# A change to a kernel

A Trainium2 kernel in raw Bass. Each change is traced through the code before it is run; then its result is given, and at the end why.

## The inputs

From the reference program:

~~~python
kernel_name = 'mk_adj_preln_d1_adj_256_ce24c2'
_drawn_inputs = setup_inputs
def setup_inputs(seed: int = 0):
    np.random.seed(seed)
    _w = jnp.asarray
    def _rec_inputs():
        import jax
        import jax.numpy as jnp
        _gk = jax.random.key(seed)
        x = -0.000929 + 1 * jax.random.normal(jax.random.fold_in(_gk, 1), (8192, 256), jnp.float32)
        _a = jax.random.bernoulli(jax.random.fold_in(_gk, 2), 0.000488281, (8192, 8192))
        adj = _a.astype(jnp.int32)
        return x, adj
    x, adj = _rec_inputs()
    def _L0_gnn_setup():
        import jax, jax.numpy as jnp
        import numpy as np
        N, IN_F, H, D = (4096, 256, 4, 64)
        NEG_SLOPE = 0.2
        key = jax.random.key(seed)
        ks = jax.random.split(key, 8)
        s_w = 1.0 / np.sqrt(H * D)
        s_u = 1.0
        return {'inputs': jax.random.normal(ks[0], (N, IN_F), jnp.float32), 'adj_mat': jax.random.randint(ks[1], (N, N), 0, 2, jnp.int32), 'weight': jax.random.normal(ks[2], (IN_F, H * D), jnp.float32) * s_w, 'weight_u': jax.random.normal(ks[3], (H, D, 1), jnp.float32) * s_u, 'weight_v': jax.random.normal(ks[4], (H, D, 1), jnp.float32) * s_u, 'bias': jax.random.normal(ks[5], (1, H * D), jnp.float32) * s_w, 'proj_w': jax.random.normal(ks[6], (H * D, IN_F), jnp.float32) * (1.0 / np.sqrt(IN_F)), 'proj_b': jax.random.normal(ks[7], (H * D,), jnp.float32) * (1.0 / np.sqrt(IN_F))}
    _L0_gnn_all = _L0_gnn_setup()
    _L0_gnn_in = {k: v for k, v in _L0_gnn_all.items() if k in ('weight', 'weight_u', 'weight_v', 'bias', 'proj_w', 'proj_b', )}
    del _L0_gnn_all
    return {
        "x": x,
        "adj": adj,
        "L0_gnn_weight": _L0_gnn_in["weight"],
        "L0_gnn_weight_u": _L0_gnn_in["weight_u"],
        "L0_gnn_weight_v": _L0_gnn_in["weight_v"],
        "L0_gnn_bias": _L0_gnn_in["bias"],
        "L0_gnn_proj_w": _L0_gnn_in["proj_w"],
        "L0_gnn_proj_b": _L0_gnn_in["proj_b"],
    }
def setup_inputs(seed=0):
    import zlib
    import numpy as np
    out = dict(_drawn_inputs(seed))
    spreads = {}
    factors = {}
    for name, (base, spread) in spreads.items():
        noise = np.random.default_rng([zlib.crc32(name.encode()), seed]).standard_normal(out[name].shape)
        drawn = base * np.exp(spread * noise) if base else spread * noise
        out[name] = jnp.asarray(drawn.astype(out[name].dtype))
    for name, factor in factors.items():
        out[name] = (out[name] * factor).astype(out[name].dtype)
    return out
~~~

## The kernel

This version passes the check below. Parts that the changes do not touch are left out, as marked.

~~~python
from contextlib import ExitStack
import concourse.bass as bass
from concourse import mybir
ALU = mybir.AluOpType
ACT = mybir.ActivationFunctionType
F32 = mybir.dt.float32
BF16 = mybir.dt.bfloat16
I32 = mybir.dt.int32
U32 = mybir.dt.uint32
AX_X = mybir.AxisListType.X
P = 128
SLOTS = 16
OWN = 5
SPILL = SLOTS - OWN
BLOCKS = OWN + 1
BITS = 8
LOAD = 4
UNITS = 4
HELD = 6
GS = 2
ALONE = 4
RING = 3
FIRST = 16
LAST = 16383
NEG = -1e30
SLOPE = 0.2
EPS = 1e-5
class Steps:
    def __init__(self, sem):
        self.sem, self.n = sem, 0
    def __call__(self, ins):
        ins.then_inc(self.sem, 1)
        self.n += 1
        return self.n
def gat_kernel(nc, x, adj, weight, weight_u, weight_v, bias, proj_wT, proj_b, out):
    N, D = x.shape
    H, HD = weight_u.shape[0], weight_u.shape[1]
    HF = H * HD
    KC = D // P
    TILES = N // P
    WORDS = N // BITS
    ROWS_STEP = P // BITS
    UT = BITS // UNITS
    BANKS = WORDS // 512
    CANDS = 64
    SEG = WORDS // (CANDS // 8)
    ROW = HF + H
    LOADS = TILES // LOAD
    assert 2 * N - 1 == LAST and LOADS == FIRST
    groups = [(t, GS) for t in range(0, TILES - ALONE, GS)] + [(t, 1) for t in range(TILES - ALONE, TILES)]
    G = len(groups)
    counts = [2, 1] * (G // 2 - 2) + [1] * (ALONE - 1)
    counts += [0] * (G + 2 - len(counts))
    assert sum(counts) == TILES - FIRST
    picks = [list(range(FIRST + sum(counts[:g]), FIRST + sum(counts[:g + 1]))) for g in range(G + 2)]
    for g in range(1, G):
        assert FIRST + sum(counts[:g]) >= groups[g][0] + groups[g][1]
    gathers = [sum(BLOCKS * groups[q][1] for q in range(g % RING, g + 1, RING)) for g in range(G)]
    R_OFF, R_ROW, R_F2, R_F1 = SLOTS, SLOTS + 1, SLOTS + 2, SLOTS + 2 + H
    REC = R_F1 + H
    SENT = R_F1 - OWN
    E_OFF, E_ROW, E_F2 = R_OFF - OWN, R_ROW - OWN, R_F2 - OWN
    with ExitStack() as ctx:
        def sb(name, shape, dt=F32):
            return ctx.enter_context(nc.sbuf_tensor(name, shape, dt))
        def ps(name, shape):
            return ctx.enter_context(nc.psum_tensor(name, shape, F32))
        def sem(name):
            return ctx.enter_context(nc.semaphore(name))
        table = nc.dram_tensor("support_table", (N, ROW), F32, kind="Internal").ap()
        adj_raw = sb("adj_raw", [P, HELD, UT, WORDS], I32)
        base = sb("base", [P, TILES, HF])
        record = sb("record", [P, TILES, REC])
        seg_top = sb("seg_top", [P, CANDS // 8])
        spilled = sb("spilled", [P, TILES], BF16)
        out_tile = sb("out_tile", [P, 4, HF])
        WIDE = RING * GS * BLOCKS * ROW
        att = sb("att", [P, WIDE])
        gathered = att[:, :].rearrange("p (r b k c) -> p r b k c", r=RING, b=GS, k=BLOCKS)
        XN = 2 * LOAD * D
        x_in = att[:, 0:XN].rearrange("p (b i d) -> p b i d", b=2, i=LOAD)
        xhat = att[:, XN:2 * XN].rearrange("p (b i d) -> p b i d", b=2, i=LOAD)
        SN = 2 * 2 * LOAD * ROW
        stage = att[:, 2 * XN:2 * XN + SN].rearrange("p (b h i c) -> p b h i c", b=2, h=2, i=LOAD)
        assert 2 * XN + SN <= WIDE
        uv_tmp = out_tile[:].rearrange("p (q c) d -> p q c d", q=2)
        ident = sb("ident", [P, P])
        ones_f = sb("ones_f", [P, 1])
        ones_b = sb("ones_b", [P, 1], BF16)
        before = sb("before", [P, P], BF16)
        minus_mid = sb("minus_mid", [P, P], BF16)
        w_all = sb("w_all", [P, KC, 2, ROW])
        uv_row = sb("uv_row", [P, 2, HF])
        bias_row = sb("bias_row", [P, HF])
        projb_row = sb("projb_row", [P, HF])
        eps_col = sb("eps_col", [P, 1])
        pack_w = sb("pack_w", [P, BITS, P], BF16)
        pack_i = sb("pack_i", [P, 1], I32)
        pack_blk = sb("pack_blk", [P, ROWS_STEP])
        ones_row = sb("ones_row", [2, P], BF16)
        place = sb("place", [2, WORDS], BF16)
        place_hi = sb("place_hi", [2, WORDS], BF16)
        bit_mask = sb("bit_mask", [P, BITS], I32)
        bit_code = sb("bit_code", [P, BITS], I32)
        bit_ramp = sb("bit_ramp", [P, BITS], I32)
        bit_one = sb("bit_one", [P, BITS], I32)
        edge_odd = sb("edge_odd", [P, P])
        edge_at = sb("edge_at", [P, 1])
        slot_no = sb("slot_no", [P, SPILL])
        row_no = sb("row_no", [P, P])
        hT = sb("hT", [P, 2, KC * P])
        stats = sb("stats", [P, LOAD, 6])
        mean_var = sb("mean_var", [P, LOAD, 2])
        std = sb("std", [P, LOAD])
        rstd = sb("rstd", [P, LOAD])
        cand = sb("cand", [P, CANDS])
        cand_rest = sb("cand_rest", [P, CANDS])
        words = sb("words", [P, 2, SLOTS])
        words_i = sb("words_i", [P, 2 * SLOTS], I32)
        marks = sb("marks", [P, 2 * SLOTS, BITS], I32)
        codes_i = sb("codes_i", [P, 2 * SLOTS, BITS], I32)
        codes = sb("codes", [P, 2, SLOTS * BITS])
        codes_rest = sb("codes_rest", [P, SLOTS * BITS])
        held = sb("held", [P, GS, SPILL])
        slot_pen = sb("slot_pen", [P, RING, GS, SPILL])
        mid = sb("mid", [P, GS])
        reach = sb("reach", [P, GS])
        distance = sb("distance", [P, GS, P])
        onehot = sb("onehot", [P, 2, GS, P])
        onehotT = sb("onehotT", [P, 2, GS, P])
        edge_rec = sb("edge_rec", [P, 2, GS, SENT])
        edge_slot = sb("edge_slot", [P, GS])
        slot_hot = sb("slot_hot", [P, 2, GS, SPILL])
        slot_nbr = sb("slot_nbr", [P, GS, SPILL])
        edge_nbr = sb("edge_nbr", [P, GS])
        idx = sb("idx", [P, RING, GS, BLOCKS], U32)
        score = sb("score", [P, GS, BLOCKS, H])
        void = sb("void", [P, GS, BLOCKS, H])
        score_slot = sb("score_slot", [P, GS, SPILL, H])
        row_score = sb("row_score", [P, GS, SLOTS, H])
        row_max = sb("row_max", [P, GS, H])
        row_ref = sb("row_ref", [P, GS, H])
        shifted = sb("shifted", [P, GS, BLOCKS, H])
        denom = sb("denom", [P, GS, H])
        rdenom = sb("rdenom", [P, GS, H])
        missed = sb("missed", [P, 4])
        verdict = sb("verdict", [1, 4])
        flag = sb("flag", [1, 1], I32)
        ps_words0 = ps("ps_words0", [P, WORDS])
# ... lines 150 to 159 left out
        def buffer_of(t):
            return 0 if t <= FIRST else (t - FIRST) % 2
# ... lines 162 to 176 left out
        s_rows_out = [sem(f"table_rows_out{b}") for b in range(2)]
        s_adj_in = [sem(f"adj_in{b}") for b in range(HELD)]
        s_adj_used = sem("adj_used")
        s_words_seen = sem("words_seen")
# ... lines 181 to 211 left out
        d_f1 = sem("dense_f1_spread")
        d_chain = [sem("dense_max_chain"), sem("dense_sum_chain")]
        d_shift = sem("dense_shifted")
        d_exp = sem("dense_exp")
        d_expT = sem("dense_exp_transposed")
        d_expT_sb = sem("dense_exp_transposed_in_sbuf")
        d_sup_in = sem("dense_support_in")
        d_part = sem("dense_partial_product")
        d_acc = sem("dense_accumulated")
        d_tail = sem("dense_tail_chain")
        d_out = sem("dense_out_ready")
        d_stored = sem("dense_out_stored")
        adj_low = adj_raw[:].rearrange("p u s e -> p (u s e)").bitcast(mybir.dt.float8e4).rearrange(
            "p (u s e o) -> p u s e o", u=HELD, s=UT, o=4)[:, :, :, :, 0]
        dn_adj = adj_raw[:, 0:UNITS].rearrange("p u s e -> p (u s e)")
        dn_adjf = att[:, 0:P]
        dn_diag, dn_s, dn_zero, dn_e, dn_eT = (
            att[:, P + q * H * P:P + (q + 1) * H * P].rearrange("p (h m) -> p h m", h=H) for q in range(5))
        dn_rest = att[:, P + 5 * H * P:]
        dn_acc = dn_rest[:, 0:HF]
        dn_sup = dn_rest[:, HF:2 * HF]
        dn_max, dn_part, dn_ref, dn_den, dn_rden = (
            dn_rest[:, 2 * HF + q * H:2 * HF + (q + 1) * H] for q in range(5))
        dn_ones = dn_rest[:, 3 * HF:3 * HF + P]
        ps_f1 = ps_words0[:, 0:H * P].rearrange("p (h m) -> p h m", h=H)
        ps_eT = ps_words0[:, 512:512 + H * P].rearrange("p (h m) -> p h m", h=H)
        adj_v = adj.rearrange("(T u s n) (m e) -> T u (n m) s e", u=UNITS, s=UT, n=ROWS_STEP, m=BITS)
        x_v = x.rearrange("(g i p) d -> g p i d", i=LOAD, p=P)
        table_v = table.rearrange("(g i p) d -> g p i d", i=LOAD, p=P)
        out_v = out.rearrange("(t p) d -> t p d", p=P)
        adj_rows = adj.rearrange("(t p) m -> t p m", p=P)
        table_rows = table[:, 0:HF].rearrange("(t p) d -> t p d", p=P)
        POOL_CONSTS = 22
        W_LOADS = 2 * KC + 4
        block = ctx.enter_context(nc.Block())
        @block.sync
        def _(sp):
            def load_x(g):
                if g >= 2:
                    sp.wait_ge(s_xhat, LOAD * (g - 1))
                    sp.wait_ge(s_basev, LOAD * (g - 1))
                sp.dma_start(x_in[:, g % 2], x_v[g]).then_inc(s_x_in[g % 2], 16)
            def load_adj(t):
                for u in range(UNITS):
                    n = UNITS * t + u
                    if n >= HELD:
                        sp.wait_ge(s_adj_used, n - HELD + 1)
                    sp.dma_start(adj_raw[:, n % HELD], adj_v[t, u]).then_inc(s_adj_in[n % HELD], 16)
            load_x(0)
            for dst, src in ((uv_row[:, 0, :], weight_u.rearrange("h d o -> o (h d)")),
                             (uv_row[:, 1, :], weight_v.rearrange("h d o -> o (h d)")),
                             (bias_row[:, :], bias),
                             (projb_row[:, :], proj_b.rearrange("(o d) -> o d", o=1))):
                sp.dma_start(dst, src.to_broadcast([P, HF])).then_inc(s_w_in, 16)
            for c in range(KC):
                sp.dma_start(w_all[:, c, 0, 0:HF], proj_wT[c * P:(c + 1) * P, :]).then_inc(s_w_in, 16)
                sp.dma_start(w_all[:, c, 1, 0:HF], weight[c * P:(c + 1) * P, :]).then_inc(s_w_in, 16)
            load_adj(0)
            load_x(1)
            load_adj(1)
            for g in range(2, LOADS):
                load_adj(g)
                load_x(g)
            for t in range(LOADS, TILES):
                load_adj(t)
            for b in range(4):
                sp.wait_ge(s_stored[b], 16 * (TILES // 4))
            sp.wait_ge(s_flag, 1)
            with sp.If(sp.value_load(flag[0:1, 0:1], min_val=0, max_val=1) > 0):
                with sp.Fori(0, TILES) as i:
                    sp.wait_ge(d_init, i + 1)
                    sp.dma_start(dn_adj, adj_rows[i]).then_inc(d_adj_in, 16)
                    with sp.Fori(0, TILES) as c:
                        sp.wait_ge(d_acc, TILES * i + c + i + 1)
                        sp.dma_start(dn_sup, table_rows[c]).then_inc(d_sup_in, 16)
                    sp.wait_ge(d_out, i + 1)
                    sp.dma_start(out_v[i], out_tile[:, 0, :]).then_inc(d_stored, 16)
                sp.wait_ge(d_stored, 16 * TILES)
        @block.tensor
        def _(pe):
            def transposes(t):
                pe.wait_ge(s_xhat, t + 1)
                if t >= 2:
                    pe.wait_ge(s_hT, t - 1)
                for c in range(KC):
                    mm = nc.tensor.transpose(ps_t[t % 2][:, c * P:(c + 1) * P],
                                             xhat[:, t // LOAD % 2, t % LOAD, c * P:(c + 1) * P], ident[:])
                mm.then_inc(s_xT, 1)
            def project(t):
                pe.wait_ge(s_hT, t + 1)
                if t >= 2:
                    pe.wait_ge(s_staged, t - 1)
                for half in range(2):
                    for c in range(KC):
                        mm = nc.tensor.matmul(ps_proj[t % 2][:, half, 0:ROW], hT[:, t % 2, c * P:(c + 1) * P],
                                              w_all[:, c, half, :], start=(c == 0), stop=(c == KC - 1))
                mm.then_inc(s_proj, 1)
            def pack_places(t):
                if buffer_of(t) == 1 and t == FIRST + 1:
                    pe.wait_ge(s_staged, TILES)
                elif t > 0:
                    pe.wait_ge(s_words_seen, t if t <= FIRST else t - 1)
                for k in range(BANKS):
                    nc.tensor.matmul(ps_words[buffer_of(t)][:, k * 512:(k + 1) * 512], ones_row[:],
                                     place[:, k * 512:(k + 1) * 512], start=True, stop=False)
            def pack_unit(t, u):
                n = UNITS * t + u
                pe.wait_ge(s_adj_in[n % HELD], 16 * (n // HELD + 1))
                for s in range(UT):
                    for k in range(BANKS):
                        mm = nc.tensor.matmul(ps_words[buffer_of(t)][:, k * 512:(k + 1) * 512],
                                              pack_w[:, u * UT + s, :], adj_low[:, n % HELD, s, k * 512:(k + 1) * 512],
                                              start=False, stop=(u == UNITS - 1 and s == UT - 1))
                mm.then_inc(s_adj_used, 1)
            pe.wait_ge(s_pool_const, POOL_CONSTS)
            pe.wait_ge(s_dve_const, 10)
            pack_places(0)
            for u in range(UNITS):
                pack_unit(0, u)
            pe.wait_ge(s_w_in, 16 * W_LOADS)
            pe.wait_ge(s_uv, 2 * KC)
            for g in range(LOADS):
                for q in range(LOAD + 1):
                    if q < LOAD:
                        transposes(LOAD * g + q)
                    if q > 0:
                        project(LOAD * g + q - 1)
                    if q == 1:
                        pack_places(g + 1)
                    if q > 0:
                        pack_unit(g + 1, q - 1)
            def offsets(g):
                first, size = groups[g]
                pe.wait_ge(s_spilled, g + 1)
                if g > 0:
                    pe.wait_ge(s_rec_sb, g)
                nc.tensor.matmul(ps_list[:, 0:size], before[:], spilled[:, first:first + size], start=True, stop=True)
                nc.tensor.matmul(ps_list[:, GS:GS + size], minus_mid[:], spilled[:, first:first + size],
                                 start=True, stop=True).then_inc(s_offset, 1)
            def edge_records(g):
                first, size = groups[g]
                pe.wait_ge(s_onehot, g + 1)
                pe.wait_ge(s_filed, g + 1)
                for b in range(size):
                    mm = nc.tensor.matmul(ps_rec[:, b], onehot[:, g % 2, b], record[:, first + b, OWN:R_F1],
                                          start=True, stop=True)
                mm.then_inc(s_rec, 1)
            def row_scores(g):
                pe.wait_ge(s_score, g + 1)
                for b in range(groups[g][1]):
                    mm = nc.tensor.matmul(ps_row[:, b].rearrange("p k h -> p (k h)"), onehotT[:, g % 2, b],
                                          score_slot[:, b].rearrange("p k h -> p (k h)"), start=True, stop=True)
                mm.then_inc(s_row, 1)
            def edge_refs(g):
                pe.wait_ge(s_ref, g + 1)
                for b in range(groups[g][1]):
                    mm = nc.tensor.matmul(ps_ref[:, b], onehot[:, g % 2, b], row_ref[:, b], start=True, stop=True)
                mm.then_inc(s_refe, 1)
            def aggregate(g):
                first, size = groups[g]
                if g > 0:
                    pe.wait_ge(s_out, first)
                for b in range(size):
                    pe.wait_ge(s_weighted, first + b + 1)
                    for k in range(BLOCKS):
                        mm = nc.tensor.matmul(ps_agg[:, b, 0:ROW], ident[:] if k < OWN else onehotT[:, g % 2, b],
                                              gathered[:, g % RING, b, k], start=(k == 0), stop=(k == BLOCKS - 1))
                    mm.then_inc(s_agg, 1)
            pe.wait_ge(s_staged, TILES)
            offsets(0)
            for g in range(G + 1):
                new = [t + 1 for t in picks[g] if t + 1 < TILES]
                for t in new[0:1]:
                    pack_places(t)
                    for u in range(UNITS // 2):
                        pack_unit(t, u)
                if g < G:
                    edge_records(g)
                if g > 0:
                    row_scores(g - 1)
                for t in new[0:1]:
                    for u in range(UNITS // 2, UNITS):
                        pack_unit(t, u)
                if g > 0:
                    edge_refs(g - 1)
                for t in new[1:]:
                    pack_places(t)
                    for u in range(UNITS):
                        pack_unit(t, u)
                if g + 1 < G:
                    offsets(g + 1)
                if g > 0:
                    aggregate(g - 1)
                if g == G:
                    pe.wait_ge(s_check, 1)
                    nc.tensor.matmul(ps_list[0:1, 0:1], missed[:, 2:3], ones_f[:], start=True, stop=True)
                    nc.tensor.matmul(ps_list[0:1, 64:64 + TILES], ones_b[:], spilled[:], start=True,
                                     stop=True).then_inc(s_missed, 1)
            pe.wait_ge(s_flag, 1)
            with pe.If(pe.value_load(flag[0:1, 0:1], min_val=0, max_val=1) > 0):
                def spread_f1(n):
                    pe.wait_ge(d_diag, n + 1)
                    nc.tensor.matmul(ps_f1, dn_ones, dn_diag, start=True, stop=True).then_inc(d_f1, 1)
                with pe.Fori(0, TILES) as i:
                    with pe.Fori(0, TILES) as c:
                        spread_f1(2 * TILES * i + c)
                    with pe.Fori(0, TILES) as c:
                        spread_f1(2 * TILES * i + TILES + c)
                        pe.wait_ge(d_exp, TILES * i + c + 1)
                        for h in range(H):
                            mm = nc.tensor.transpose(ps_eT[:, h, :], dn_e[:, h, :], ident[:])
                        mm.then_inc(d_expT, 1)
                        pe.wait_ge(d_sup_in, 16 * (TILES * i + c + 1))
                        pe.wait_ge(d_expT_sb, TILES * i + c + 1)
                        for h in range(H):
                            mm = nc.tensor.matmul(ps_agg[:, 0, h * HD:(h + 1) * HD], dn_eT[:, h, :],
                                                  dn_sup[:, h * HD:(h + 1) * HD], start=True, stop=True)
                        mm.then_inc(d_part, 1)
        @block.scalar
        def _(act):
            step = Steps(s_act)
            def deviation(g):
                act.wait_ge(s_stats, g + 1)
                nc.scalar.activation(std[:], mean_var[:, :, 1], ACT.Sqrt, bias=eps_col[:, 0:1]).then_inc(s_std, 1)
            def transposed(t):
                act.wait_ge(s_xT, t + 1)
                if t >= 2:
                    act.wait_ge(s_proj, t - 1)
                nc.scalar.activation(hT[:, t % 2, :], ps_t[t % 2][:, 0:KC * P], ACT.Relu).then_inc(s_hT, 1)
            def staged(t):
                act.wait_ge(s_proj, t + 1)
                nc.scalar.activation(stage[:, t // LOAD % 2, :, t % LOAD, :], ps_proj[t % 2][:, :, 0:ROW],
                                     ACT.Copy).then_inc(s_staged, 1)
            act.wait_ge(s_dve_const, 10)
            deviation(0)
            for g in range(LOADS):
                for q in range(LOAD + 1):
                    if q < LOAD:
                        transposed(LOAD * g + q)
                    if q == 1 and g >= 2:
                        act.wait_ge(s_based, LOAD * (g - 1))
                        act.wait_ge(s_rows_out[g % 2], 16 * (g // 2))
                    if q > 0:
                        staged(LOAD * g + q - 1)
                    if q == 2 and g + 1 < LOADS:
                        deviation(g + 1)
                act.wait_ge(s_staged, LOAD * (g + 1))
                act.dma_start(table_v[g], stage[:, g % 2, 1]).then_inc(s_rows_out[g % 2], 16)
            def clear(g):
                size = groups[g][1]
                if g >= RING:
                    last, n = groups[g - RING]
                    act.wait_ge(s_agg, last + n)
                nc.scalar.activation(gathered[:, g % RING, 0:size, :, HF:],
                                     row_no[:, 0:size * BLOCKS * H].rearrange("p (b k h) -> p b k h", b=size, k=BLOCKS),
                                     ACT.Copy, scale=0.0, bias=NEG).then_inc(s_cleared, 1)
            def distances(g):
                first, size = groups[g]
                act.wait_ge(s_spilled, g + 1)
                if g > 0:
                    act.wait_ge(s_onehot, g)
# ... lines 473 to 484 left out
            def record_edges(g):
                size = groups[g][1]
                act.wait_ge(s_rec, g + 1)
                if g >= 2:
                    act.wait_ge(s_score, g - 1)
                nc.scalar.activation(edge_rec[:, g % 2, 0:size], ps_rec[:, 0:size], ACT.Copy).then_inc(s_rec_sb, 1)
            def exponential(g):
                size = groups[g][1]
                act.wait_ge(s_shifted, g + 1)
                for b in range(size):
                    last = nc.scalar.activation(gathered[:, g % RING, b, :, HF:], shifted[:, b], ACT.Exp)
                last.then_inc(s_exp, 1)
            def store_out(g):
                first, size = groups[g]
                for t in range(first, first + size):
                    act.wait_ge(s_out, t + 1)
                    act.dma_start(out_v[t], out_tile[:, t % 4, :]).then_inc(s_stored[t % 4], 16)
# ... lines 502 to 573 left out
            def gather(g, b, k):
                pool.indirect_dma_start(gathered[:, g % RING, b, k, :], None, table,
                                        bass.IndirectOffsetOnAxis(idx[:, g % RING, b, k:k + 1], 0),
                                        bounds_check=N - 1, oob_is_err=False).then_inc(s_gather[g % RING], 16)
            def gather_own(g):
                pool.wait_ge(s_idx_own, g + 1)
                pool.wait_ge(s_cleared, g + 1)
                for b in range(groups[g][1]):
                    for k in range(OWN):
                        gather(g, b, k)
            def gather_spill(g):
                pool.wait_ge(s_idx_spill, g + 1)
                for b in range(groups[g][1]):
                    gather(g, b, OWN)
# ... lines 588 to 591 left out
        def _(dve):
# ... lines 593 to 595 left out
            def after(n):
                dve.wait_ge(s_dve, n)
# ... lines 598 to 631 left out
            def pick_words(t, at):
                ps = ps_words[buffer_of(t)]
                dve.wait_ge(s_adj_used, UNITS * (t + 1))
                for s in range(CANDS // 8):
                    last = v.max(cand[:, s * 8:(s + 1) * 8], ps[:, s * SEG:(s + 1) * SEG])
                last.then_inc(s_words_seen, 1)
                dve.wait_ge(s_words_seen, t + 1)
                v.tensor_tensor(seg_top[:], seg_top[:], cand[:, 7::8], ALU.max)
                after(step(v.max(words[:, at, 0:8], cand[:])))
                after(step(v.match_replace(cand_rest[:], words[:, at, 0:8], cand[:], 0.0)))
                return step(v.max(words[:, at, 8:16], cand_rest[:]))
# ... lines 643 to 658 left out
                    after(step(v.match_replace(codes_rest[:], record[:, t, 0:8], codes[:, b], 0.0)))
                    n = step(v.max(record[:, t, 8:16], codes_rest[:]))
                return n
            for g in range(LOADS):
                dve.wait_ge(s_x_in[g % 2], 16 * (g // 2 + 1))
                if g > 0:
                    dve.wait_ge(s_std, g)
                for q in range(LOAD):
                    last = v.bn_stats(stats[:, q, :], x_in[:, g % 2, q, :])
                after(step(last))
                for q in range(LOAD):
                    last = v.bn_aggr(mean_var[:, q, :], stats[:, q, :])
                last.then_inc(s_stats, 1)
                dve.wait_ge(s_stats, g + 1)
                dve.wait_ge(s_std, g + 1)
                after(step(v.reciprocal(rstd[:], std[:])))
                if g >= 2:
                    dve.wait_ge(s_xT, LOAD * (g - 1))
                for q in range(LOAD):
                    v.tensor_scalar(xhat[:, g % 2, q, :], x_in[:, g % 2, q, :], mean_var[:, q, 0:1],
                                    rstd[:, q:q + 1], ALU.subtract, ALU.mult).then_inc(s_xhat, 1)
                picked = split_words(g, 1, pick_words(g, 0))
            def list_own(g):
                first, size = groups[g]
                after(picked)
                if g > 0:
                    dve.wait_ge(s_slot_pen, g)
                nbr = record[:, first:first + size, 0:SLOTS]
                n = step(v.tensor_single_scalar(held[:, 0:size], nbr[:, :, OWN:], 0.0, ALU.is_gt))
                if g >= RING:
                    dve.wait_ge(s_gather[g % RING], 16 * gathers[g - RING])
                v.tensor_scalar(idx[:, g % RING, 0:size, 0:OWN], nbr[:, :, 0:OWN], -1.0, float(LAST), ALU.mult,
                                ALU.add).then_inc(s_idx_own, 1)
                after(n)
                with nc.allow_low_precision(reason="counts up to 11 are exact"):
                    v.tensor_reduce(spilled[:, first:first + size], held[:, 0:size], AX_X,
                                    ALU.add).then_inc(s_spilled, 1)
            def one_hot(g):
                size = groups[g][1]
                dve.wait_ge(s_distance, g + 1)
                for b in range(size):
                    last = v.tensor_scalar(onehot[:, g % 2, b], distance[:, b], reach[:, b:b + 1], None, ALU.is_lt)
                last.then_inc(s_onehot, 1)
            def list_spill(g):
                size = groups[g][1]
                rec = edge_rec[:, g % 2, 0:size]
                hot = slot_hot[:, g % 2, 0:size]
                dve.wait_ge(s_rec_sb, g + 1)
                after(step(v.tensor_scalar(edge_slot[:, 0:size], rec[:, :, E_OFF], -1.0, edge_at[:, 0:1], ALU.mult,
                                           ALU.add)))
                after(step(v.tensor_tensor(hot, slot_no[:].unsqueeze(1).to_broadcast([P, size, SPILL]),
                                           edge_slot[:, 0:size].unsqueeze(2).to_broadcast([P, size, SPILL]),
                                           ALU.is_equal)))
                after(step(v.tensor_tensor(slot_nbr[:, 0:size], hot, rec[:, :, 0:SPILL], ALU.mult)))
                after(step(v.tensor_reduce(edge_nbr[:, 0:size], slot_nbr[:, 0:size], AX_X, ALU.add)))
                v.tensor_scalar(idx[:, g % RING, 0:size, OWN], edge_nbr[:, 0:size], -1.0, float(LAST), ALU.mult,
                                ALU.add).then_inc(s_idx_spill, 1)
                for b in range(size):
                    v.tensor_scalar(onehotT[:, g % 2, b], row_no[:], rec[:, b, E_ROW:E_ROW + 1], None, ALU.is_equal)
            def scores(g):
                first, size = groups[g]
                rows = gathered[:, g % RING, 0:size]
                sc, vd = score[:, 0:size], void[:, 0:size]
                dve.wait_ge(s_gather[g % RING], 16 * gathers[g])
                f2 = record[:, first:first + size, R_F2:R_F1]
                v.tensor_tensor(sc[:, :, 0:OWN], rows[:, :, 0:OWN, HF:],
                                f2.unsqueeze(2).to_broadcast([P, size, OWN, H]), ALU.add)
                after(step(v.tensor_tensor(sc[:, :, OWN], rows[:, :, OWN, HF:],
                                           edge_rec[:, g % 2, 0:size, E_F2:], ALU.add)))
                flat = sc.rearrange("p b k h -> p (b k h)")
                after(step(v.scalar_tensor_tensor(flat, flat, SLOPE, flat, ALU.mult, ALU.max)))
                vflat = vd.rearrange("p b k h -> p (b k h)")
                after(step(v.tensor_single_scalar(vflat, flat, 0.0, ALU.is_equal)))
                own = row_score[:, 0:size, 0:OWN].rearrange("p b k h -> p b (k h)")
                v.scalar_tensor_tensor(own, vd[:, :, 0:OWN].rearrange("p b k h -> p b (k h)"), NEG,
                                       sc[:, :, 0:OWN].rearrange("p b k h -> p b (k h)"), ALU.mult, ALU.add)
                after(step(v.scalar_tensor_tensor(sc[:, :, OWN], vd[:, :, OWN], NEG, sc[:, :, OWN], ALU.mult,
                                                  ALU.add)))
                v.tensor_tensor(score_slot[:, 0:size],
                                slot_hot[:, g % 2, 0:size].unsqueeze(3).to_broadcast([P, size, SPILL, H]),
                                sc[:, :, OWN].unsqueeze(2).to_broadcast([P, size, SPILL, H]),
                                ALU.mult).then_inc(s_score, 1)
            def row_maximum(g):
                size = groups[g][1]
                dve.wait_ge(s_row, g + 1)
                dve.wait_ge(s_slot_pen, g + 1)
                after(step(v.tensor_tensor(row_score[:, 0:size, OWN:], ps_row[:, 0:size],
                                           slot_pen[:, g % RING, 0:size].unsqueeze(3).to_broadcast(
                                               [P, size, SPILL, H]), ALU.add)))
                after(step(v.tensor_reduce(row_max[:, 0:size], row_score[:, 0:size].rearrange("p b k h -> p b h k"),
                                           AX_X, ALU.max)))
                flat = row_max[:, 0:size].rearrange("p b h -> p (b h)")
                v.scalar_tensor_tensor(row_ref[:, 0:size].rearrange("p b h -> p (b h)"), flat, 0.1 * NEG, flat,
                                       ALU.is_gt, ALU.mult).then_inc(s_ref, 1)
            def shift(g):
                size = groups[g][1]
                dve.wait_ge(s_ref, g + 1)
                if g > 0:
                    dve.wait_ge(s_exp, g)
                v.tensor_tensor(shifted[:, 0:size, 0:OWN], row_score[:, 0:size, 0:OWN],
                                row_ref[:, 0:size].unsqueeze(2).to_broadcast([P, size, OWN, H]), ALU.subtract)
                dve.wait_ge(s_refe, g + 1)
                v.tensor_tensor(shifted[:, 0:size, OWN], score[:, 0:size, OWN], ps_ref[:, 0:size],
                                ALU.subtract).then_inc(s_shifted, 1)
            def weigh(g):
                dve.wait_ge(s_exp, g + 1)
                for b in range(groups[g][1]):
                    rows = gathered[:, g % RING, b]
                    r = rows[:, :, 0:HF].rearrange("p k (h d) -> p k h d", h=H)
                    v.tensor_tensor(r, r, rows[:, :, HF:].unsqueeze(3).to_broadcast([P, BLOCKS, H, HD]),
                                    ALU.mult).then_inc(s_weighted, 1)
            def output(g):
                first, size = groups[g]
                dve.wait_ge(s_agg, first + size)
                after(step(v.tensor_single_scalar(denom[:, 0:size], ps_agg[:, 0:size, HF:ROW], 0.5, ALU.max)))
                after(step(v.reciprocal(rdenom[:, 0:size], denom[:, 0:size])))
                for b in range(size):
                    t = first + b
                    if t >= 4:
                        dve.wait_ge(s_stored[t % 4], 16 * (t // 4))
                    for h in range(H):
                        cols = slice(h * HD, (h + 1) * HD)
                        last = v.scalar_tensor_tensor(out_tile[:, t % 4, cols], ps_agg[:, b, cols],
                                                      rdenom[:, b, h:h + 1], base[:, t, cols], ALU.mult, ALU.add)
                    last.then_inc(s_out, 1)
            dve.wait_ge(s_based, TILES)
            list_own(0)
            for g in range(G + 2):
                if g < G:
                    one_hot(g)
                if 0 < g <= G:
                    scores(g - 1)
                n = picked
                for at, t in enumerate(picks[g][0:1]):
                    n = pick_words(t, at)
                if g < G:
                    list_spill(g)
                if g >= 2:
                    output(g - 2)
                if 0 < g <= G:
                    row_maximum(g - 1)
                for at, t in enumerate(picks[g][1:]):
                    n = pick_words(t, at + 1)
                if 0 < g <= G:
                    shift(g - 1)
                if picks[g]:
                    picked = split_words(picks[g][0], len(picks[g]), n)
                if g + 1 < G:
                    list_own(g + 1)
                if 0 < g <= G:
                    weigh(g - 1)
                if g == G - 1:
                    after(picked)
                    v.tensor_reduce(missed[:, 0:1], record[:, :, SLOTS - 1], AX_X, ALU.max)
                    after(step(v.tensor_reduce(missed[:, 1:2], seg_top[:], AX_X, ALU.max)))
                    after(step(v.tensor_single_scalar(missed[:, 1:2], missed[:, 1:2], float(WORDS), ALU.is_ge)))
                    v.tensor_tensor(missed[:, 2:3], missed[:, 1:2], missed[:, 0:1], ALU.add).then_inc(s_check, 1)
            dve.wait_ge(s_missed, 1)
            v.tensor_single_scalar(verdict[:, 0:1], ps_list[0:1, 0:1], 0.0, ALU.not_equal)
            after(step(v.tensor_reduce(verdict[:, 1:2], ps_list[0:1, 64:64 + TILES], AX_X, ALU.max)))
            after(step(v.tensor_single_scalar(verdict[:, 2:3], verdict[:, 1:2], float(P), ALU.is_gt)))
            v.tensor_tensor(flag[:], verdict[:, 0:1], verdict[:, 2:3], ALU.max).then_inc(s_flag, 1)
            dve.wait_ge(s_flag, 1)
            with dve.If(dve.value_load(flag[0:1, 0:1], min_val=0, max_val=1) > 0):
                LINKS = [8, 8]
                def dense_scores(i, c, second, link):
                    n = 2 * TILES * i + TILES * second + c
                    v.tensor_copy(dn_adjf, dn_adj[:, bass.ds(c * P, P)])
                    v.tensor_tensor(dn_diag, ident[:].unsqueeze(1).to_broadcast([P, H, P]),
                                    record[:, bass.ds(c, 1), R_F1:].rearrange("p o h -> p h o").to_broadcast([P, H, P]),
                                    ALU.mult).then_inc(d_diag, 1)
                    dve.wait_ge(d_f1, n + 1)
                    link(v.tensor_tensor(dn_s, ps_f1, record[:, bass.ds(i, 1), R_F2:R_F1].rearrange(
                        "p o h -> p h o").to_broadcast([P, H, P]), ALU.add))
                    link(v.scalar_tensor_tensor(dn_s, dn_s, SLOPE, dn_s, ALU.mult, ALU.max))
                    link(v.tensor_tensor(dn_s, dn_s, dn_adjf.unsqueeze(1).to_broadcast([P, H, P]), ALU.mult))
                    link(v.tensor_scalar(dn_zero, dn_s, 0.0, NEG, ALU.is_equal, ALU.mult))
                    link(v.tensor_tensor(dn_s, dn_s, dn_zero, ALU.add))
                def chain(at, second):
                    n = [0]
                    def link(ins):
                        n[0] += 1
                        ins.then_inc(d_chain[second], 1)
                        dve.wait_ge(d_chain[second], LINKS[second] * at + n[0])
                    return n, link
                with dve.Fori(0, TILES) as i:
                    v.memset(dn_acc, 0.0).then_inc(d_tail, 1)
                    v.memset(dn_den, 0.0).then_inc(d_tail, 1)
                    v.memset(dn_max, NEG).then_inc(d_tail, 1)
                    v.memset(dn_ones, 1.0).then_inc(d_tail, 1)
                    dve.wait_ge(d_tail, 7 * i + 4)
                    dve.sem_inc(d_init)
                    dve.sem_inc(d_acc)
                    dve.wait_ge(d_adj_in, 16 * (i + 1))
                    dve.sem_inc(s_gate_dve)
                    with dve.Fori(0, TILES) as c:
                        n, link = chain(TILES * i + c, 0)
                        dense_scores(i, c, 0, link)
                        link(v.tensor_reduce(dn_part, dn_s, AX_X, ALU.max))
                        link(v.tensor_tensor(dn_max, dn_max, dn_part, ALU.max))
                        link(v.scalar_tensor_tensor(dn_ref, dn_max, 0.1 * NEG, dn_max, ALU.is_gt, ALU.mult))
                        assert n[0] == LINKS[0]
                    with dve.Fori(0, TILES) as c:
                        at = TILES * i + c
                        n, link = chain(at, 1)
                        dense_scores(i, c, 1, link)
                        v.tensor_tensor(dn_s, dn_s, dn_ref.unsqueeze(2).to_broadcast([P, H, P]),
                                        ALU.subtract).then_inc(d_shift, 1)
                        dve.wait_ge(d_exp, at + 1)
                        link(v.tensor_reduce(dn_part, dn_e, AX_X, ALU.add))
                        link(v.tensor_tensor(dn_den, dn_den, dn_part, ALU.add))
                        dve.wait_ge(d_part, at + 1)
                        link(v.tensor_tensor(dn_acc, dn_acc, ps_agg[:, 0, 0:HF], ALU.add))
                        assert n[0] == LINKS[1]
                        dve.sem_inc(d_acc)
                    v.tensor_single_scalar(dn_den, dn_den, 0.5, ALU.max).then_inc(d_tail, 1)
                    dve.wait_ge(d_tail, 7 * i + 5)
                    v.reciprocal(dn_rden, dn_den).then_inc(d_tail, 1)
                    dve.wait_ge(d_tail, 7 * i + 6)
                    v.tensor_tensor(dn_acc.rearrange("p (h d) -> p h d", h=H), dn_acc.rearrange("p (h d) -> p h d", h=H),
                                    dn_rden.unsqueeze(2).to_broadcast([P, H, HD]), ALU.mult).then_inc(d_tail, 1)
                    dve.wait_ge(d_tail, 7 * i + 7)
                    v.tensor_tensor(out_tile[:, 0, :], dn_acc,
                                    base[:, bass.ds(i, 1), :].rearrange("p o d -> p (o d)"), ALU.add).then_inc(d_out, 1)
                    dve.wait_ge(d_stored, 16 * (i + 1))
def kernel(x, adj, L0_gnn_weight, L0_gnn_weight_u, L0_gnn_weight_v, L0_gnn_bias, L0_gnn_proj_w, L0_gnn_proj_b):
    import numpy as _np
    import concourse.bacc as _bacc
    from concourse import mybir as _mybir
    from concourse.bass_utils import run_bass_kernel_spmd as _run
    nc = _bacc.Bacc("TRN2", target_bir_lowering=False, num_devices=1)
    given = {"x": x, "adj": adj, "weight": L0_gnn_weight, "weight_u": L0_gnn_weight_u,
             "weight_v": L0_gnn_weight_v, "bias": L0_gnn_bias,
             "proj_wT": _np.asarray(L0_gnn_proj_w).T, "proj_b": L0_gnn_proj_b}
    arrays, args = {}, []
    for name, a in given.items():
        a = _np.ascontiguousarray(a)
        arrays[f"in_{name}"] = a
        args.append(nc.dram_tensor(f"in_{name}", a.shape, _mybir.dt.from_np(a.dtype), kind="ExternalInput").ap())
    out = nc.dram_tensor("out", tuple(x.shape), F32, kind="ExternalOutput").ap()
    gat_kernel(nc, *args, out)
    r = _run(nc, [arrays], core_ids=[0])
    return r.results[0]["out"]
~~~

## The check

Each version is built for the chip and then run in the instruction-level simulator with its race detector on. The run must end, and the outputs must be finite and agree with the reference within bounds. A version can fail by a data race, a semaphore race, a deadlock, NaN or inf, wrong values, a read of memory that it has not written, or a refusal by the build. The simulator fills memory that was never written with NaN and refuses most reads of bytes that still belong to an earlier tile.

## Change 1, to the kernel above

~~~diff
--- before.py
+++ after.py
@@ -15,8 +15,8 @@
 BLOCKS = OWN + 1
 BITS = 8
 LOAD = 4
-UNITS = 4
-HELD = 6
+UNITS = 8
+HELD = 12
 GS = 2
 ALONE = 4
 RING = 3
@@ -786,11 +786,11 @@
             for g in range(G + 2):
                 if g < G:
                     one_hot(g)
-                if 0 < g <= G:
-                    scores(g - 1)
                 n = picked
                 for at, t in enumerate(picks[g][0:1]):
                     n = pick_words(t, at)
+                if 0 < g <= G:
+                    scores(g - 1)
                 if g < G:
                     list_spill(g)
                 if g >= 2:
~~~

### Trace

1. The diff has two hunks.
   - Hunk 1: `UNITS` 4→8 and `HELD` 6→12. It touches `UT`, `adj_raw`, the `s_adj_in` list, `adj_v`, `adj_low`, `dn_adj`, the thresholds on `s_adj_used`, and every loop that calls `pack_unit`.
   - Hunk 2: in the DVE steady loop, `pick_words` of the first pick now precedes `scores(g - 1)`. It touches `cand`, `cand_rest`, `words`, `seg_top`, `s_words_seen`, `s_score` and `gathered`.

2. Shapes and space. `UT = BITS // UNITS` goes from 2 to 1. `adj_raw` holds 12·1·1024·4 = 49152 bytes per partition, against 6·2·1024·4 = 49152 before, so nothing grows. `adj_v` splits 128 rows as u=8, s=1, n=16, with m=8 column blocks; 16·8 gives 128 partitions. `dn_adj` takes 8 units of 1024 words, which is 8192 = N. `pack_w[:, u * UT + s, :]` runs over 0..7, all its entries. Six more semaphores are taken; the Trainium skill's page on the architecture gives 256 per core, and the printed lists leave ample room.

3. Do the slots recycle safely? SP waits `s_adj_used >= n - HELD + 1`, that is n-11. Load n=12 goes to slot 0 and waits for 1, the increment of `pack_unit(0, 0)`, which read slot 0. Load n=16 goes to slot 4 and waits for 5. Load n=23 goes to slot 11 and waits for 12. The arrival wait is `16 * (n // HELD + 1)`, one semaphore per slot. As long as PE consumes n in order, this holds.

4. Does PE consume every n? For tile 0, `for u in range(UNITS): pack_unit(0, u)` gives 8 increments, so `s_adj_used` = 8. In the LayerNorm loop the call is `if q > 0: pack_unit(g + 1, q - 1)` under `for q in range(LOAD + 1)`. `LOAD` stays 4, so q-1 takes 0, 1, 2, 3 only. With `UNITS` = 4 that was the whole tile; with 8, units 4..7 of tiles 1..16 have no call anywhere. The steady loop packs t+1 for t in `picks`, starting with tile 17, so it does not supply them either.

5. First trip, g=0. PE's `pack_places(1)` waits for `s_words_seen` 1. DVE's `pick_words(0)` waits for `s_adj_used` 8, which is met, so `s_words_seen` becomes 1. PE packs n=8, 9, 10, 11 and `s_adj_used` reaches 12. Those loads were issued without an obstacle: n=8..11 have no use wait.

6. Second trip, g=1. DVE writes xhat of group 1 before its pick, so PE's `transposes(4)` can go on once `load_x(1)` has landed and ACT has supplied `s_std`. DVE then enters `pick_words(1)` with `dve.wait_ge(s_adj_used, UNITS * (t + 1))`, needing 16, and the count is 12. PE passes q=0, then at q=1 does `transposes(5)`, `project(4)` and `pack_places(2)`. That last call takes the branch `pe.wait_ge(s_words_seen, t if t <= FIRST else t - 1)`, which needs 2. The second increment comes only from `pick_words(1)`. PE's next `pack_unit(2, 0)` stands behind this wait in PE's own program.

7. Can another increment break the cycle? `s_adj_used` is incremented in `pack_unit` only, in the printed lines, and all its calls are on PE. The other increments of `s_words_seen` lie in later picks on DVE. SP stops at `load_adj(3)`, n=24, which needs 13. ACT and the omitted parts would have to increment a pick's or a pack's semaphore, and no printed line suggests that. DVE waits for PE and PE for DVE, on every schedule.

8. Is something met earlier? Tile 0 gets its `stop` at u=7, s=0. `pack_places(1)` opens bank groups only after DVE's eight segment reads have completed through `s_words_seen`. Tile 1's unfinished accumulation in `ps_words0` is never read, because DVE is still waiting. No race arises from this on the printed lines.

9. Hunk 2, briefly. DVE at g=0 picks tile 16, and at g=1 picks tile 18, packed by PE during its trip 0. That trip needs `s_onehot` and `s_filed`, not `s_score`. The moved call writes `cand`, `cand_rest`, `words` and `seg_top`, none of which `scores` reads. PE's `row_scores(g - 1)` merely waits longer. The reorder creates no cycle of its own, and the run never reaches it. `distances` and `split_words` are partly left out and the finding does not rest on them.

10. Weighing: the operands, space and slot counts stand up, while the four missing units per tile are certain. The forecast is a hang in the first phase, with DVE stuck at `s_adj_used >= 16` (value 12) and PE at `s_words_seen >= 2` (value 1). The wrong packed words that missing units would otherwise give lie behind it.

Verdict before the run: it deadlocks (chance of passing: 2 in 100).

### Result

The version deadlocked.

~~~text
DeadlockException: Deadlock detected!
simulate(): machine quiescent with 37 timeline(s) still parked — deadlock:
  core 0 I-102: parked on SemWait { wait: SyncWait { sync_type: semaphore, id: 130, ant_name: Some("adj_used"), wait_mode: sem_ge_imm, wait_value: Some(13), wait_reg: None }, receive_overhead_ns: 0 }
  core 0 I-1274: parked on SemWait { wait: SyncWait { sync_type: semaphore, id: 131, ant_name: Some("words_seen"), wait_mode: sem_ge_imm, wait_value: Some(2), wait_reg: None }, receive_overhead_ns: 29 }
  core 0 I-4408: parked on SemWait { wait: SyncWait { sync_type: semaphore, id: 110, ant_name: Some("xT_ready"), wait_mode: sem_ge_imm, wait_value: Some(7), wait_reg: None }, receive_overhead_ns: 4 }
  core 0 I-5602: parked on SemWait { wait: SyncWait { sync_type: semaphore, id: 113, ant_name: Some("staged"), wait_mode: sem_ge_imm, wait_value: Some(6), wait_reg: None }, receive_overhead_ns: 35 }
[cut]
~~~

## Trying a fix

Steps 4 to 6 found it: the cut message shows `words_seen` wanted at 2, PE's `pack_places(2)`, and `adj_used` at 13, SP's load n=24, the count being 12. A repair must call all eight units per prologue tile, in order, at the existing `q` places.

~~~diff
--- before.py
+++ after.py
@@ -340,5 +340,6 @@
                         pack_places(g + 1)
                     if q > 0:
-                        pack_unit(g + 1, q - 1)
+                        for u in range(UNITS * (q - 1) // LOAD, UNITS * q // LOAD):
+                            pack_unit(g + 1, u)
             def offsets(g):
                 first, size = groups[g]
~~~

Values 1 to 4 of `q` now give units 0-1, 2-3, 4-5 and 6-7, so each prologue tile adds 8 to `s_adj_used` and `pick_words(1)` gets its 16. `load_adj(2)` needs at most 12, supplied in PE's first trip. The remaining risk is the moved `pick_words`, not reached before: its tile is packed one PE trip earlier, and `scores` shares no tensor with it, so a hidden cycle or race looks unlikely. Chance of passing: 90 in 100.

The patched version passed the check.

The pass confirms that the eight units per prologue tile close the wait, and the moved `pick_words` now ran to the end; no run tested that hunk alone, nor the patched version on a chip. The patch cures the fault and gives up no overlap or part of the change. "must call" is too strong about "the existing `q` places": all eight calls could also stand together after `pack_places(g + 1)`.

## Why change 1 failed

A wait for at least a count can end only if the increments it needs are not themselves behind it. The wait `UNITS * (t + 1)` counts in one constant and the loop that supplied it ran over another, `LOAD`. Both were 4 before the change, and only that equality protected these lines. The rule comes from the code's own counts. The Trainium skill's page on debugging hangs names unsatisfiable semaphore waits as a cause of hangs, so a chip would hang too (not run).

The trace in hindsight. Steps 4 to 6 decided it, and the run bears them out. Step 7's remark on omitted parts rested on unseen lines; the deadlock agrees with it. Step 8's absence of an earlier race agrees with a run that got as far as the deadlock. The patched version keeps the larger `UNITS` and `HELD` and the moved `scores(g - 1)`, so its pass agrees with step 9, that the reorder creates no cycle of its own, and with step 3, that the slots recycle safely once PE consumes every n in order; both hunks ran together only, in the simulator.

To carry over. When a constant that sets how many units make up a tile is changed, find every loop that issues those units under a different constant (here `LOAD`) and compare the increments it gives with the wait that counts in the changed one.
